# A change to a kernel

A Trainium2 kernel in raw Bass. Each change is traced through the code before it is run; then its result is given, and at the end why.

## The inputs

The reference program's inputs, by name, type and shape:

~~~text
x: float32 [32, 128, 128]
ctx_768: float32 [32, 77, 96]
g_xattn: float32 [1]
g_ffn: float32 [1]
L0_xattn_norm_g: float32 [128]
L0_xattn_norm_b: float32 [128]
L0_xattn_tnorm_g: float32 [96]
L0_xattn_tnorm_b: float32 [96]
L0_xattn_Wq: float32 [128, 128]
L0_xattn_bq: float32 [128]
L0_xattn_Wk: float32 [96, 128]
L0_xattn_bk: float32 [128]
L0_xattn_Wv: float32 [96, 128]
L0_xattn_bv: float32 [128]
L0_ffn_w_router: float32 [128, 8]
L0_ffn_w1: float32 [8, 128, 128]
L0_ffn_w2: float32 [8, 128, 128]
~~~

## The kernel

This version passes the check below. Parts that the changes do not touch are left out, as marked.

~~~python
from contextlib import ExitStack
import concourse.bass as bass
from concourse import mybir
ALU = mybir.AluOpType
ACT = mybir.ActivationFunctionType
AX = mybir.AxisListType
F32 = mybir.dt.float32
F32R = mybir.dt.float32r
U32 = mybir.dt.uint32
G = 4
CH = 4
SPLITS = 2
SLOTS = 4
EPS = 1e-5
def landed(s, par, dmas=1):
    return dmas * (8 * (s - par) + 16)
def at(steps, n, name):
    return len(steps) * n + steps.index(name) + 1
AB_USES = [
    (-1, "turn2"), (0, "s1c2"), (-1, "route2"), (0, "s1d2"), (0, "mT2"), (0, "s1a3"), (0, "s1b3"),
    (-1, "turn3"), (0, "s1c3"), (-1, "route3"), (0, "s1d3"), (1, "v"), (0, "mT3"),
    (1, "s1a0"), (1, "s1b0"),
# ... lines 23 to 27 left out
AB_SHIFT = {name: -shift for shift, name in AB_USES}
def ab_order(step, tiles):
    return [name for shift, name in AB_USES
            if 0 <= step + shift < tiles and (name, step + shift) not in (("q", 0), ("q", 1))]
STATS = ["ctx_stats", "x_stats", "ctx_moments", "x_moments"]
NORM = ["ctx_normed", "x_normed"]
NORM_P = ["cvar_eps", "crstd", "var_eps", "rstd"]
MAXP = ["hi", "lo"]
POST = ["recip", "scaled", "x1", "stats", "moments", "normed"]
LATE = ["top", "x_lo"]
POST_P = ["var_eps", "rstd"]
GATE = ["diff", "index", "den", "idx_f", "eq1", "eq2", "second", "both", "gates"]
def flamingo_kernel(nc, x, ctx, g_xattn, g_ffn, norm_g, norm_b, tnorm_g, tnorm_b,
                    Wq, bq, Wk, bk, Wv, bv, w_router, w1, w2, out):
    B, T, D = x.shape
    N, L = ctx.shape[1:]
    E = w_router.shape[1]
    H = 16
    HD = D // H
    S = B // G
    GT = G * T
    NP = N + 1
    J = CH
    QROWS = J * HD
    QR = 3 * QROWS
    Q_DMAS = 3
    K_HI_DMAS, K_LO_DMAS, K_SHARED = 2 * J, J, 2
    MR = QR + SPLITS * J
    NC = H // CH
    VC = 2 * HD
    VT = 2 * VC
    SCALE = float(HD) ** -0.5
    GATE_CUTS = (0, 2, 5, E)
# ... lines 61 to 63 left out
    out_v = out.rearrange("(s g) t d -> s t g d", g=G)
    gates_dram = nc.dram_tensor("gates_scratch", [2, E, G, T], F32, kind="Internal").ap()
    with ExitStack() as stack:
        def sb(name, shape, dt=F32):
            return stack.enter_context(nc.sbuf_tensor(name, shape, dt))
        def sem(name):
            return stack.enter_context(nc.semaphore(name))
        def sems(name, n):
            return [sem(f"{name}{i}") for i in range(n)]
# ... lines 73 to 89 left out
        CONSTS, ONES, WEIGHTS = 11, 3, 3
        HW_WEIGHTS = 18
        NG, NB_, BQ, BK, TG, TB, GX, GF, BQS = range(9)
        def col(i, n=128):
            return vec[0:n, i:i + 1]
# ... lines 95 to 115 left out
        mT = sb("mT", [SPLITS * H, 2, T], F32R)
        LR = NC
# ... lines 118 to 141 left out
        y_out = sb("y_out", [T, 2, G, D])
        def ps(name):
            return stack.enter_context(nc.psum_tensor(name, [128, 512], F32))
        bank_s2 = [ps("s2_0"), ps("s2_1")]
        bank_h = [ps("h_0"), ps("h_1")]
        bank_y = ps("y")
        bank_c = ps("c")
        bank_ab = [ps("ab_0"), ps("ab_1")]
# ... lines 150 to 154 left out
        ab_ready, ab_taken = sems("ab_ready", 2), sems("ab_taken", 2)
# ... lines 156 to 160 left out
        m_in = sems("m_in", G)
        s2_ready = sem("s2_ready")
        p_done, pv_done, o_taken, o_turned = sem("p_done"), sem("pv_done"), sem("o_taken"), sem("o_turned")
        post_d, post_p, late_d = sem("post_d"), sem("post_p"), sem("late_d")
# ... lines 165 to 167 left out
        xT_done, hi_k, hi_q, v_done = sem("xT_done"), sem("hi_k"), sem("hi_q"), sem("v_done")
        h_ready, u_done, hs_done, y_done = sem("h_ready"), sem("u_done"), sem("hs_done"), sem("y_done")
        y_added = sem("y_added")
        relu_done, y_weighed, den_inverted = sem("relu_done"), sem("y_weighed"), sem("den_inverted")
        stored = sems("stored", 2)
        gates_turned, gates_copied = sem("gates_turned"), sem("gates_copied")
        bias_turned, bias_in = sem("bias_turned"), sem("bias_in")
        q_rows, q_rows_hi, q_rows_made = sem("q_rows"), sem("q_rows_hi"), sem("q_rows_made")
        held_apart = sem("held_apart")
        block = stack.enter_context(nc.Block())
        def apart(eng):
            eng.sem_inc(held_apart, 1)
        def ab(s, name):
            step = s + AB_SHIFT[name]
            k = sum(len(ab_order(t, S)) for t in range(-2, step)) + ab_order(step, S).index(name)
            return k % 2, k // 2 + 1
        def steps(step):
            for i in range(-2, S + 2):
                step(i, i % 2)
        def ffn_units(i, j):
            return ((i - 2, 0, (i - 2, 3), (None, 4, 5)), (i - 2, 0, (i - 2, 5), (None, 6, 7)),
                    (i - 1, 1, (i - 2, 7), (None, 0, 1)), (i - 1, 1, (i - 1, 1), (None, 2, 3)))[j]
        def slots(i, par):
            def batch(t, b):
                t, d, b = t + b // G, (b // G) % 2, b % G
                return (t, par ^ d, b) if exists(t) else None
            for j in range(SLOTS):
                near = {k: batch(i, j + k) for k in range(-3, 4)}
                nxt = (i + 1, 1 - par) if exists(i + 1) else None
                third = (i + 2, par) if exists(i + 2) else None
                sf, d, (sp, ep), experts = ffn_units(i, j)
                held = (sp, sp % 2, ep) if exists(sp) else None
                ffn = (sf, par ^ d, held, experts if exists(sf) else (None,) * 3)
                yield j, near, nxt, third, ffn
        def exists(t):
            return 0 <= t < S
        def clear_values(eng, engine, par):
            engine.memset(vs[:, par], 0.0).then_inc(v_ones[par], 1)
            eng.wait_ge(v_ones[par], 1)
            for odd in range(2):
                k = VC * odd + HD
                engine.memset(vs[:, par].rearrange("n b (m o) k -> n o (b m) k", o=2)[:, odd, :, k:k + 1],
                              1.0).then_inc(v_ones[par], 1)
        def k_hi_landed(s, par):
            return landed(s, par, K_HI_DMAS) - 16 * K_SHARED
        def k_lo_landed(s, par):
            return landed(s, par, K_LO_DMAS) + 16 * K_SHARED
        def q_landed(s, par):
            return landed(s - 2, par, Q_DMAS)
        q_banks = [bank_h[0], bank_h[1], bank_y, bank_c]
        def last(t):
            return t == S - 1
        def spread(t):
            return exists(t) and not last(t)
        weigh_banks = [bank_y, bank_c, bank_s2[0], bank_s2[1]]
        @block.sync
        def _(sp):
            def load(s, par):
                sp.dma_start(ctx_sb[:, par], ctx_v[s]).then_inc(first_in[par], 16)
                sp.dma_start(x_sb[:, par], x_v[s]).then_inc(first_in[par], 16)
            def stack_k(s, par):
                if s >= 2:
                    sp.wait_ge(s2_ready, NC * G * (s - 1))
                    apart(sp)
                if s < 2:
                    sp.wait_ge(zeroed[par], 2)
                sp.wait_ge(hi_k, s + 1)
                for term in (0, 2):
                    for i in range(J):
# ... lines 237 to 253 left out
            def max_rows(s, par, j):
                bank, n = ab(s, f"mT{j}")
                sp.wait_ge(ab_taken[bank], n)
                sp.dma_start(qs[QR:MR, par, :, T * j:T * j + T].bitcast(F32),
                             mT[:, j % 2, :].bitcast(F32)).then_inc(m_in[j], 16)
            def spread_gates(s, par):
                sp.wait_ge(gates_copied, s + 1)
                sp.dma_start(gates_dram[par].rearrange("e b t -> (e b) t"), gatesT[:, :]).then_inc(g_stored[par], 16)
            def broadcast_gates(s, par, part):
                if part == 0:
                    sp.wait_ge(g_stored[par], landed(s, par))
                e0, e1 = GATE_CUTS[part], GATE_CUTS[part + 1]
                src = gates_dram[par, e0:e1].rearrange("e b t -> (e b t)").rearrange("(o n) -> o n", o=1)
                sp.dma_start(gb[:, par, e0:e1].rearrange("p e n -> p (e n)"),
                             src.broadcast_to([D, (e1 - e0) * GT])).then_inc(g_in[par][part], 16)
# ... lines 269 to 281 left out
            def unit_rows(par):
                sp.wait_ge(zeroed[par], 2)
                sp.wait_ge(ones_made, 1)
                for i in range(J):
                    r = QR + SPLITS * i
                    sp.dma_start(ks[r:r + SPLITS, par, :, i, :].bitcast(F32),
                                 ones[:, :].rearrange("p (o n) -> p o n", o=1).broadcast_to([SPLITS, NC, G * NP]))\
                        .then_inc(ones_in[par], 16)
            unit_rows(0)
            def step(i, par):
                for j, near, nxt, third, ffn in slots(i, par):
                    if near[2]:
                        max_rows(*near[2])
                    if j == 1 and spread(i - 1):
                        spread_gates(i - 1, 1 - par)
                        broadcast_gates(i - 1, 1 - par, 0)
                    if j == 2 and spread(i - 1):
                        broadcast_gates(i - 1, 1 - par, 1)
                        broadcast_gates(i - 1, 1 - par, 2)
                    if j == 3 and third:
                        stack_k(i + 2, par)
                        if i >= 0:
                            stack_q(i + 2, par, 0)
                            stack_q(i + 2, par, 1)
                        if i == -2:
                            unit_rows(1)
            steps(step)
            for par in range(2):
                sp.wait_ge(stored[par], 16 * (S // 2))
        @block.tensor
        def _(pe):
            def claim(s, name):
                bank, n = ab(s, name)
                if n > 1:
                    pe.wait_ge(ab_taken[bank], n - 1)
                return bank_ab[bank], ab_ready[bank]
            def transpose_ctx(s):
                pe.wait_ge(norm_d, at(NORM, s, "ctx_normed"))
                p, ready = claim(s, "ctxT")
                for b in range(G):
                    mm = nc.tensor.transpose(p[0:L, N * b:N * b + N], cn[:, b, :], ident[0:N, 0:N])
                mm.then_inc(ready, 1)
            def transpose_x(s):
                pe.wait_ge(norm_d, at(NORM, s, "x_normed"))
                p, ready = claim(s, "xT")
                for b in range(G):
                    mm = nc.tensor.transpose(p[:, T * b:T * b + T], xn[:, b, :], ident[:, :])
                mm.then_inc(ready, 1)
            def project_keys(s):
                bank, n = ab(s, "ctxT")
                pe.wait_ge(ab_taken[bank], n)
                if s == 0:
                    pe.wait_ge(w_made, 1)
                p, ready = claim(s, "k")
                nc.tensor.matmul(p[:, 0:G * N], wk[:, :], cnT[0:L, :], start=True, stop=True).then_inc(ready, 1)
            def project_queries(s):
                bank, n = ab(s, "xT")
                pe.wait_ge(ab_taken[bank], n)
                if s == 2:
                    pe.wait_ge(w_made, 6)
                p, ready = claim(s, "q")
                nc.tensor.matmul(p[:, :], wq[:, :], xnT[:, :], start=True, stop=True).then_inc(ready, 1)
            def keep_on(bank, n):
                for _ in range(n):
                    nc.tensor.matmul(bank[:, 0:2 * T].rearrange("p (o t) -> p o t", o=2), ident[:, :],
                                     ident[:, :].rearrange("p (o t) -> p o t", o=1).broadcast_to([128, 2, T]),
                                     start=True, stop=True)
# ... lines 349 to 365 left out
            def project_values(s):
# ... lines 367 to 369 left out
                for b in range(G):
                    mm = nc.tensor.matmul(p[0:N, D * b:D * b + D], cnT[:, N * b:N * b + N], wv[:, :],
                                          start=True, stop=True)
                mm.then_inc(ready, 1)
            def stacked(s, par):
                pe.wait_ge(k_stacked[par], k_hi_landed(s, par))
                pe.wait_ge(k_lo_stacked[par], k_lo_landed(s, par))
                if s >= 2:
                    pe.wait_ge(q_stacked[par], q_landed(s, par))
            def scores(s, par, j, c):
                if j == 0 and c == 0:
                    stacked(s, par)
                if j == 0 and s < 2:
                    pe.wait_ge(q_rows_made, NC * s + c + 1)
                p, ready = claim(s, f"s1{'abcd'[c]}{j}")
                nc.tensor.matmul(p[:, 0:J * NP].rearrange("t (i n) -> t i n", n=NP), qs[0:QR, par, c, T * j:T * j + T],
                                 ks[0:QR, par, c, :, NP * j:NP * j + NP], start=True, stop=True).then_inc(ready, 1)
            def max_turn(s, par, j):
                pe.wait_ge(max_d, at(MAXP, G * s + j, "lo"))
                p, ready = claim(s, f"mT{j}")
                apart(pe)
                nc.tensor.transpose(p[0:SPLITS * H, 0:T],
                                    m_parts[:, :, :, :].rearrange("t i a c -> t (i a c)").bitcast(F32),
                                    ident[:, :]).then_inc(ready, 1)
            def scoresT(s, par, j, c):
                if s < 2 and (j, c) == (0, 0):
                    pe.wait_ge(ones_in[par], 16 * J)
                if c == 0:
                    pe.wait_ge(m_in[j], 16 * s + 16)
                m = NC * (G * s + j) + c
                if m >= 2:
                    pe.wait_ge(p_done, m - 1)
                p = bank_s2[c % 2]
                for i in range(J):
                    mm = nc.tensor.matmul(p[0:N, T * i:T * i + T], ks[:, par, c, i, NP * j:NP * j + N],
                                          qs[:, par, c, T * j:T * j + T], start=True, stop=True)
                mm.then_inc(s2_ready, 1)
            def values(s, par, j, c):
                n = G * s + j
                m = NC * n + c
                if c == 0:
                    bank, k = ab(s, "v")
                    pe.wait_ge(v_done, s + 1)
                    pe.wait_ge(ab_taken[bank], k)
                    if s < 2 and j == 0:
                        pe.wait_ge(v_ones[par], ONES)
                    if n == 0:
                        pe.wait_ge(q_rows_made, 2 * NC)
                    if n > 0:
                        pe.wait_ge(o_taken, n)
                        pe.wait_ge(post_d, at(POST, n - 1, "scaled"))
                pe.wait_ge(p_done, m + 1)
                r = T * (c // 2)
                for i in range(J):
                    mm = nc.tensor.matmul(bank_c[VT * i:VT * i + VT, r:r + T], vs[:, par, j, NC * i + c, :],
                                          p32[:, c, T * i:T * i + T], start=(c == 0), stop=(c % 2 == 1),
                                          skip_group_check=True)
                mm.then_inc(pv_done, 1)
            def turn_heads(s, par, j):
                n = G * s + j
                pe.wait_ge(o_taken, n + 1)
                if n > 0:
                    pe.wait_ge(post_d, at(POST, n - 1, "scaled"))
                for r in range(2, 4):
                    mm = nc.tensor.transpose(bank_c[:, T * r:T * r + T], oT[:, T * r - 2 * T:T * r - T], ident[:, :])
                mm.then_inc(o_turned, 1)
            def turn(s, par, j):
                pe.wait_ge(post_d, at(POST, G * s + j, "normed"))
                p, ready = claim(s, f"turn{j}")
                nc.tensor.transpose(p[:, 0:T], xn2[:, :], ident[:, :]).then_inc(ready, 1)
            def route(s, par, j):
                if (s, j) == (0, 0):
                    pe.wait_ge(experts_in, 16 * 3)
                pe.wait_ge(xT_done, G * s + j + 1)
                p, ready = claim(s, f"route{j}")
                nc.tensor.matmul(p[:, 0:E], xT32[:, j % 2, :], wr[:, :], start=True, stop=True).then_inc(ready, 1)
            def gates_turn(s):
                pe.wait_ge(gate_d, at(GATE, s, "gates"))
                if s > 0:
                    pe.wait_ge(u_done, E * s - 1)
                nc.tensor.transpose(bank_h[0][0:G * E, 0:T], gates[:, :, :].rearrange("t e b -> t (e b)"),
                                    ident[:, :]).then_inc(gates_turned, 1)
            def hidden(s, par, e):
                if (s, e) == (0, 0):
                    pe.wait_ge(experts_made, 3)
                if e == 0:
                    pe.wait_ge(late_d, at(LATE, G * s + G - 1, "x_lo"))
                    pe.wait_ge(gates_copied, min(s + 1, S - 1))
                if last(s) and e >= 2:
                    pe.wait_ge(relu_done, e - 1)
                elif E * s + e >= 2:
                    pe.wait_ge(u_done, E * s + e - 1)
                p = bank_h[e % 2]
                nc.tensor.matmul(p[:, :], w1_lo[:, e, :], x_hi[:, par, :], start=True, stop=False)
                nc.tensor.matmul(p[:, :], w1_hi[:, e, :], x_lo[:, par, :], start=False, stop=False)
                nc.tensor.matmul(p[:, :], w1_hi[:, e, :], x_hi[:, par, :], start=False, stop=True).then_inc(h_ready, 1)
            def output(s, par, e):
                pe.wait_ge(hs_done, E * s + e + 1)
                if e == 0 and s > 0:
                    pe.wait_ge(y_added, s)
                for b in range(G):
                    mm = nc.tensor.matmul(bank_y[:, D * b:D * b + D], hs[:, e % 2, T * b:T * b + T], w2s[:, e, :],
                                          start=(e == 0 and b == 0), stop=(e == E - 1), skip_group_check=True)
                mm.then_inc(y_done, 1)
            def output_alone(s, par, e):
                pe.wait_ge(hs_done, E * s + e + 1)
                if e == 0:
                    pe.wait_ge(y_added, s)
                if e == 1:
                    pe.wait_ge(post_d, at(POST, G * s + G - 1, "scaled"))
                if e in (2, 3):
                    pe.wait_ge(p_done, NC * G * (s + 1))
                if e >= len(weigh_banks):
                    pe.wait_ge(y_weighed, e - len(weigh_banks) + 1)
                p = weigh_banks[e % len(weigh_banks)]
                for b in range(G):
                    mm = nc.tensor.matmul(p[:, D * b:D * b + D], hs[:, e % 2, T * b:T * b + T], w2s[:, e, :],
                                          start=True, stop=True)
                mm.then_inc(y_done, 1)
            pe.wait_ge(const_made, CONSTS)
            def step(i, par):
                for j, near, nxt, third, ffn in slots(i, par):
                    sf, pf, held, e = ffn
                    if near[-2]:
                        turn(*near[-2])
                    output_of = output_alone if last(sf) else output
                    if held:
                        (output_alone if last(held[0]) else output)(*held)
                    if near[2]:
                        scores(*near[2], 2)
                    if near[-1]:
                        values(*near[-1], 3)
                    if near[-2]:
                        route(*near[-2])
                    if near[2]:
# ... lines 505 to 522 left out
                        keep_on(bank_h[0], 2)
                    if near[2]:
                        max_turn(*near[2])
                    if near[0]:
                        values(*near[0], 0)
                    if j == 3 and third:
                        (project_queries if i >= 0 else project_query_rows)(third[0])
                    if e[2] is not None:
# ... lines 531 to 540 left out
                        keep_on(bank_s2[1], 4)
                    if near[1]:
                        scoresT(*near[1], 0)
                    if e[1] is not None:
                        output_of(sf, pf, e[1])
                    if near[3]:
                        scores(*near[3], 1)
                    if i == 0 or (i == 1 and j < 2):
                        keep_on(bank_h[1], 2 if i else 1)
                    if near[0]:
                        values(*near[0], 1)
                    if j == 2 and third:
                        transpose_x(third[0])
                    if near[0]:
                        values(*near[0], 2)
                    if j == 1 and spread(i - 1):
                        gates_turn(i - 1)
                    if i == -1 and j in (1, 2):
# ... lines 559 to 561 left out
        def _(act):
            def evacuate_xT(s):
                bank, n = ab(s, "xT")
                act.wait_ge(ab_ready[bank], n)
                nc.scalar.activation(xnT[:, :], bank_ab[bank][:, :], ACT.Identity, bias=col(NB_),
                                     scale=col(NG)).then_inc(ab_taken[bank], 1)
            def evacuate_ctxT(s):
                bank, n = ab(s, "ctxT")
                act.wait_ge(ab_ready[bank], n)
                nc.scalar.activation(cnT[0:L, :], bank_ab[bank][0:L, 0:G * N], ACT.Identity, bias=col(TB, L),
                                     scale=col(TG, L)).then_inc(ab_taken[bank], 1)
            def max_store(s, par, j):
                bank, k = ab(s, f"mT{j}")
                act.wait_ge(ab_ready[bank], k)
                if j >= 2:
                    act.wait_ge(m_in[j - 2], 16 * s + 16)
                elif s > 0:
                    act.wait_ge(m_in[j + 2], 16 * s)
                nc.scalar.activation(mT[:, j % 2, :], bank_ab[bank][0:SPLITS * H, 0:T],
                                     ACT.Copy).then_inc(ab_taken[bank], 1)
            def gate_rows(s):
                act.wait_ge(gates_turned, s + 1)
                nc.scalar.activation(gatesT[:, :], bank_h[0][0:G * E, 0:T], ACT.Copy).then_inc(gates_copied, 1)
            def evacuate_k(s, par):
                bank, n = ab(s, "k")
# ... lines 587 to 595 left out
            def evacuate_q(s, par):
                bank, n = ab(s, "q")
                act.wait_ge(ab_ready[bank], n)
                if s > 2:
                    act.wait_ge(q_stacked[1 - par], q_landed(s - 1, 1 - par))
                nc.scalar.activation(q_hi[:, :], bank_ab[bank][:, :], ACT.Identity,
                                     bias=col(BQS)).then_inc(hi_q, 1)
# ... lines 603 to 623 left out
            def evacuate_heads(s, par, j):
                act.wait_ge(pv_done, NC * (G * s + j) + NC)
                nc.scalar.activation(oT[:, :], bank_c[:, 0:2 * T], ACT.Copy).then_inc(o_taken, 1)
            def evacuate_turned(s, par, j):
                bank, n = ab(s, f"turn{j}")
                act.wait_ge(ab_ready[bank], n)
                nc.scalar.activation(xT32[:, j % 2, :], bank_ab[bank][:, 0:T], ACT.Copy).then_inc(xT_done, 1)
                nc.scalar.activation(x_hi[:, par, T * j:T * j + T], bank_ab[bank][:, 0:T],
                                     ACT.Copy).then_inc(ab_taken[bank], 1)
            def exponent(s, par, j, c):
                m = NC * (G * s + j) + c
                act.wait_ge(s2_ready, m + 1)
                if m >= LR:
                    act.wait_ge(pv_done, m - LR + 1)
                src = bank_s2[c % 2][0:N, :]
                nc.scalar.activation(p32[:, c, :], src, ACT.Exp).then_inc(p_done, 1)
            def square(s, e):
                n = E * s + e
                act.wait_ge(u_done, n + 1)
                if n >= 2:
                    act.wait_ge(y_done, n - 1)
                nc.scalar.activation(hs[:, e % 2, :], u[:, e % 2, :], ACT.Square).then_inc(hs_done, 1)
            def relu_square(s, e):
                n = E * s + e
                act.wait_ge(h_ready, n + 1)
                act.wait_ge(hs_done, n - 1)
                nc.scalar.activation(u[:, e % 2, :], bank_h[e % 2][:, :], ACT.Relu).then_inc(relu_done, 1)
                act.wait_ge(relu_done, e + 1)
                act.wait_ge(y_done, n - 1)
                nc.scalar.activation(hs[:, e % 2, :], u[:, e % 2, :], ACT.Square).then_inc(hs_done, 1)
            def prepare_experts():
                act.wait_ge(experts_in, 16 * 3)
                nc.scalar.activation(w1_hi[:, :, :], w1_in[:, :, :], ACT.Copy).then_inc(experts_made, 1)
                act.wait_ge(tanh_done, 1)
                nc.scalar.activation(w2s[:, :, :], w2s[:, :, :], ACT.Copy, scale=col(GF)).then_inc(experts_made, 1)
            def gate_exp(s):
                act.wait_ge(gate_d, at(GATE, s, "diff"))
                nc.scalar.activation(gt[:, 1, :], gt[:, 0, :], ACT.Exp).then_inc(gate_e, 1)
                nc.scalar.activation(gt[:, 2, :], gt[:, 0, :], ACT.Exp, scale=0.5).then_inc(gate_e, 1)
# ... lines 663 to 675 left out
            def step(i, par):
                for j, near, nxt, third, ffn in slots(i, par):
                    sf, pf, held, e = ffn
                    squared = relu_square if last(sf) else square
                    if near[-1]:
                        evacuate_heads(*near[-1])
                    if near[0]:
                        exponent(*near[0], 1)
                    if j == 1 and exists(i - 1):
                        gate_exp(i - 1)
                    if j == 3 and third:
                        evacuate_k(*third)
                    if j == 1 and nxt:
                        evacuate_v(*nxt)
                    if e[0] is not None:
                        squared(sf, e[0])
                    if near[2]:
                        max_store(*near[2])
                    if (i, j) == (-1, 2):
                        prepare_experts()
                    if near[0]:
                        exponent(*near[0], 2)
                    if e[1] is not None:
                        squared(sf, e[1])
                    if j == 3 and third:
                        (evacuate_q if i >= 0 else split_query_rows)(*third)
                    if j == 2 and third:
                        evacuate_ctxT(third[0])
                    if near[0]:
                        exponent(*near[0], 3)
                    if e[2] is not None:
                        squared(sf, e[2])
                    if j == 2 and third:
                        evacuate_xT(third[0])
                    if j == 1 and near[1]:
                        exponent(*near[1], 0)
                    if j == 1 and spread(i - 1):
                        gate_rows(i - 1)
                    if near[-1]:
                        evacuate_turned(*near[-1])
                    if j != 1 and near[1]:
                        exponent(*near[1], 0)
            steps(step)
        @block.vector
        def _(dve):
# ... lines 721 to 772 left out
            def low_queries(s, par):
                bank, n = ab(s, "q")
                dve.wait_ge(hi_q, s - 1)
                nc.vector.scalar_tensor_tensor(out=q_lo[:, :], in0=bank_ab[bank][:, :], scalar=col(BQS),
                                               in1=q_hi[:, :].bitcast(F32), op0=ALU.add,
                                               op1=ALU.subtract).then_inc(ab_taken[bank], 1)
                yield
# ... lines 780 to 832 left out
            def normalise2(s, par, j):
                n = G * s + j
                dve.wait_ge(post_p, at(POST_P, n, "rstd"))
                nc.vector.tensor_scalar(xn2[:, :], x1[:, s % 3, j, :], mv2[:, 0:1], rs2[:, 1:2], ALU.subtract,
                                        ALU.mult).then_inc(post_d, 1)
            def low_x(s, par, j):
                bank, k = ab(s, f"turn{j}")
                dve.wait_ge(ab_taken[bank], k)
                nc.vector.tensor_tensor(x_lo[:, par, T * j:T * j + T], xT32[:, j % 2, :],
                                        x_hi[:, par, T * j:T * j + T].bitcast(F32), ALU.subtract).then_inc(late_d, 1)
            def routed(s, par, j):
                n = G * s + j
                bank, k = ab(s, f"route{j}")
                dve.wait_ge(ab_ready[bank], k)
                apart(dve)
                nc.vector.max(top[:, j, :], bank_ab[bank][:, 0:E]).then_inc(late_d, 1)
                nc.vector.tensor_copy(logits[:, j, :], bank_ab[bank][:, 0:E]).then_inc(ab_taken[bank], 1)
# ... lines 850 to 893 left out
            def gated(s, par, e):
                n = E * s + e
                if e in GATE_CUTS:
                    dve.wait_ge(g_in[par][GATE_CUTS.index(e)], landed(s, par))
                dve.wait_ge(h_ready, n + 1)
                if n >= 2:
                    dve.wait_ge(hs_done, n - 1)
                nc.vector.scalar_tensor_tensor(out=u[:, e % 2, :], in0=bank_h[e % 2][:, :], scalar=0.0,
                                               in1=gb[:, par, e, :], op0=ALU.max, op1=ALU.mult).then_inc(u_done, 1)
            def weighed(s, par, e):
                p = weigh_banks[e % len(weigh_banks)]
                dve.wait_ge(y_done, E * s + e + 1)
                if e == 0:
                    dve.wait_ge(gate_d, at(GATE, s, "gates"))
                    dve.wait_ge(stored[par], landed(s - 2, par))
                else:
                    dve.wait_ge(y_weighed, e)
                for b in range(G):
                    ins = nc.vector.scalar_tensor_tensor(out=y_out[:, par, b, :], in0=p[:, D * b:D * b + D],
                                                         scalar=gates[:, e, b:b + 1],
                                                         in1=x1[:, s % 3, b, :] if e == 0 else y_out[:, par, b, :],
                                                         op0=ALU.mult, op1=ALU.add)
                ins.then_inc(y_weighed if e < E - 1 else y_added, 1)
            def finish(s, par):
                dve.wait_ge(y_done, E * s + E)
                if s >= 2:
                    dve.wait_ge(stored[par], landed(s - 2, par))
                nc.vector.tensor_tensor(y_out[:, par].rearrange("t b d -> t (b d)"),
                                        x1[:, s % 3].rearrange("t b d -> t (b d)"), bank_y[:, :],
                                        ALU.add).then_inc(y_added, 1)
            def chained(*stages):
                for stage in stages:
                    yield from stage
            tops = {}
            def tops_of(batch):
                if batch not in tops:
                    tops[batch] = maximum(*batch)
                return tops[batch]
            def take(stage, count=1):
                for _ in range(count):
                    next(stage, None)
# ... lines 935 to 955 left out
            def step(i, par):
                for j, near, nxt, third, ffn in slots(i, par):
# ... lines 958 to 981 left out
                    take(top_scores)
                    if held and last(held[0]):
                        weighed(*held)
                    if j == 2 and exists(i - 2) and not last(i - 2):
                        finish(i - 2, par)
                    if near[-2]:
                        routed(*near[-2])
                    take(top_scores)
# ... lines 990 to 995 left out
                    take(gating)
                    take(gating)
                    take(top_scores)
                    if e[0] is not None:
                        gated_or_weighed(sf, pf, e[0])
                    take(gating)
                    take(post)
                    take(top_scores)
                    take(post)
                    take(gating)
                    take(gating)
                    take(prepare, 4 if j == 2 else 1)
                    take(post)
                    if e[1] is not None:
                        gated_or_weighed(sf, pf, e[1])
                    take(prepare)
                    if e[2] is not None and not last(sf):
                        gated(sf, pf, e[2])
                    take(prepare)
# ... lines 1015 to 1019 left out
                    take(prepare)
                    if near[3]:
                        take(tops_of(near[3]))
                    if near[-1]:
                        normalise2(*near[-1])
                    take(prepare, 9)
            steps(step)
        @block.gpsimd
        def _(pool):
# ... lines 1029 to 1037 left out
            def rstd(s, par, j):
                n = G * s + j
                pool.wait_ge(post_d, at(POST, n, "moments"))
                apart(pool)
                nc.gpsimd.tensor_scalar(rs2[:, 0:1], mv2[:, 1:2], EPS, None, ALU.add).then_inc(post_p, 1)
                pool.wait_ge(post_p, at(POST_P, n, "var_eps"))
                nc.gpsimd.tensor_tensor(rs2[:, 1:2], rs2[:, 0:1], neg_half[:, 0:1], ALU.pow).then_inc(post_p, 1)
            def gate_roots(s):
                pool.wait_ge(gate_d, at(GATE, s, "den"))
                nc.gpsimd.tensor_tensor(gt[:, 4, :], gt[:, 3, :], neg_half[:, :], ALU.pow).then_inc(gate_p, 1)
            def load(s, par):
                pool.wait_ge(norm_d, at(NORM, s - 2, "x_normed"))
                apart(pool)
                pool.dma_start(ctx_sb[:, par], ctx_v[s]).then_inc(ctx_in[par], 16)
                pool.dma_start(x_sb[:, par], x_v[s]).then_inc(x_in[par], 16)
            def load_rows(s, par):
                if s >= 2:
                    pool.wait_ge(post_d, at(POST, G * (s - 2) + G - 1, "x1"))
                    apart(pool)
                pool.dma_start(x_res[:, par], x_v[s]).then_inc(res_in[par], 16)
            def stack_low_k(s, par):
                if s >= 2:
                    pool.wait_ge(s2_ready, NC * G * (s - 1))
                    apart(pool)
                if s < 2:
                    pool.wait_ge(zeroed[par], 2)
                bank, n = ab(s, "k")
                pool.wait_ge(ab_taken[bank], n)
                apart(pool)
                for i in range(J):
                    r = QROWS + HD * i
                    pool.dma_start(ks[r:r + HD, par, :, i, :].bitcast(F32),
                                   k_lo[QROWS * i:QROWS * i + QROWS].rearrange("p b n -> p (b n)").bitcast(F32))\
                        .then_inc(k_lo_stacked[par], 16)
                for i in range(K_SHARED if s < 2 else 0):
                    r = 2 * QROWS + HD * i
                    pool.dma_start(ks[r:r + HD, par, :, i, :].bitcast(F32),
                                   k_hi[QROWS * i:QROWS * i + QROWS].rearrange("p b n -> p (b n)").bitcast(F32))\
                        .then_inc(k_lo_stacked[par], 16)
            def low_experts():
                pool.wait_ge(experts_made, 1)
                nc.gpsimd.tensor_tensor(w1_lo[:, :, :], w1_in[:, :, :], w1_hi[:, :, :].bitcast(F32),
                                        ALU.subtract).then_inc(experts_made, 1)
            def store(s, par):
                pool.wait_ge(y_added, s + 1)
                apart(pool)
                pool.dma_start(out_v[s], y_out[:, par]).then_inc(stored[par], 16)
# ... lines 1085 to 1093 left out
            def step(i, par):
                for j, near, nxt, third, ffn in slots(i, par):
                    if (i, j) == (-1, 0):
                        nc.gpsimd.memset(ks[:, 1, 2:4].bitcast(F32), 0.0).then_inc(zeroed[1], 1)
                    if j == (0 if i == -1 else 2) and third:
                        norm_rstd(third[0], "ctx")
                        norm_rstd(third[0], "x")
                    if (i, j) == (-1, 0):
                        clear_values(pool, nc.gpsimd, 1)
                    if j == 1 and spread(i - 1):
                        gate_roots(i - 1)
                    if j == (2 if i == -1 else 0) and nxt:
                        load_rows(*nxt)
                    if (i, j) == (0, 0):
                        low_experts()
                    if near[-1]:
                        rstd(*near[-1])
                    if j == 3 and third:
                        stack_low_k(*third)
                    if j == (3 if i == -1 else 1) and i > -2 and exists(i + 3):
                        load(i + 3, 1 - par)
                    if j == 2 and exists(i - 2):
                        store(i - 2, par)
            steps(step)
_INS = ["x", "ctx_768", "g_xattn", "g_ffn", "L0_xattn_norm_g", "L0_xattn_norm_b", "L0_xattn_tnorm_g",
        "L0_xattn_tnorm_b", "L0_xattn_Wq", "L0_xattn_bq", "L0_xattn_Wk", "L0_xattn_bk", "L0_xattn_Wv",
        "L0_xattn_bv", "L0_ffn_w_router", "L0_ffn_w1", "L0_ffn_w2"]
def kernel(**inputs):
# ... lines 1122 to 1127 left out
    for name in _INS:
        a = _np.ascontiguousarray(inputs[name])
        arrays[f"in_{name}_dram"] = a
        args.append(nc.dram_tensor(f"in_{name}_dram", a.shape, _mybir.dt.from_np(a.dtype), kind="ExternalInput").ap())
    args.append(nc.dram_tensor("out_0_dram", tuple(inputs["x"].shape), _mybir.dt.float32, kind="ExternalOutput").ap())
# ... lines 1133 to 1136 left out
~~~

## The check

Each version is built for the chip and then run in the instruction-level simulator with its race detector on. The run must end, and the outputs must be finite and agree with the reference within bounds. A version can fail by a data race, a semaphore race, a deadlock, NaN or inf, wrong values, a read of memory that it has not written, or a refusal by the build. The simulator fills memory that was never written with NaN and refuses most reads of bytes that still belong to an earlier tile.

## Change 1, to the kernel above

~~~diff
--- before.py
+++ after.py
@@ -173,6 +173,7 @@
         gates_turned, gates_copied = sem("gates_turned"), sem("gates_copied")
         bias_turned, bias_in = sem("bias_turned"), sem("bias_in")
         q_rows, q_rows_hi, q_rows_made = sem("q_rows"), sem("q_rows_hi"), sem("q_rows_made")
+        last_weighed, last_stored = sem("last_weighed"), sem("last_stored")
         held_apart = sem("held_apart")
         block = stack.enter_context(nc.Block())
         def apart(eng):
@@ -219,7 +220,7 @@
             return t == S - 1
         def spread(t):
             return exists(t) and not last(t)
-        weigh_banks = [bank_y, bank_c, bank_s2[0], bank_s2[1]]
+        weigh_banks = [bank_c, bank_s2[0], bank_s2[1], bank_y]
         @block.sync
         def _(sp):
             def load(s, par):
@@ -306,13 +307,18 @@
                         if i == -2:
                             unit_rows(1)
             steps(step)
+            for half in range(2):
+                b = 2 * half
+                sp.wait_ge(last_weighed, half + 1)
+                sp.dma_start(out_v[S - 1][:, b:b + 2], y_out[:, (S - 1) % 2, b:b + 2]).then_inc(last_stored, 16)
             for par in range(2):
-                sp.wait_ge(stored[par], 16 * (S // 2))
+                sp.wait_ge(stored[par], 16 * (S // 2 - (par == (S - 1) % 2)))
+            sp.wait_ge(last_stored, 16 * 2)
         @block.tensor
         def _(pe):
-            def claim(s, name):
+            def claim(s, name, free=False):
                 bank, n = ab(s, name)
-                if n > 1:
+                if n > 1 and not free:
                     pe.wait_ge(ab_taken[bank], n - 1)
                 return bank_ab[bank], ab_ready[bank]
             def transpose_ctx(s):
@@ -386,8 +392,7 @@
                                  ks[0:QR, par, c, :, NP * j:NP * j + NP], start=True, stop=True).then_inc(ready, 1)
             def max_turn(s, par, j):
                 pe.wait_ge(max_d, at(MAXP, G * s + j, "lo"))
-                p, ready = claim(s, f"mT{j}")
-                apart(pe)
+                p, ready = claim(s, f"mT{j}", True)
                 nc.tensor.transpose(p[0:SPLITS * H, 0:T],
                                     m_parts[:, :, :, :].rearrange("t i a c -> t (i a c)").bitcast(F32),
                                     ident[:, :]).then_inc(ready, 1)
@@ -408,17 +413,18 @@
                 n = G * s + j
                 m = NC * n + c
                 if c == 0:
-                    bank, k = ab(s, "v")
-                    pe.wait_ge(v_done, s + 1)
-                    pe.wait_ge(ab_taken[bank], k)
+                    if j == 0:
+                        bank, k = ab(s, "v")
+                        pe.wait_ge(v_done, s + 1)
+                        pe.wait_ge(ab_taken[bank], k)
                     if s < 2 and j == 0:
                         pe.wait_ge(v_ones[par], ONES)
                     if n == 0:
                         pe.wait_ge(q_rows_made, 2 * NC)
                     if n > 0:
-                        pe.wait_ge(o_taken, n)
                         pe.wait_ge(post_d, at(POST, n - 1, "scaled"))
-                pe.wait_ge(p_done, m + 1)
+                if c == NC - 1 or n == G * S - 1:
+                    pe.wait_ge(p_done, m + 1)
                 r = T * (c // 2)
                 for i in range(J):
                     mm = nc.tensor.matmul(bank_c[VT * i:VT * i + VT, r:r + T], vs[:, par, j, NC * i + c, :],
@@ -428,45 +434,37 @@
             def turn_heads(s, par, j):
                 n = G * s + j
                 pe.wait_ge(o_taken, n + 1)
-                if n > 0:
-                    pe.wait_ge(post_d, at(POST, n - 1, "scaled"))
                 for r in range(2, 4):
                     mm = nc.tensor.transpose(bank_c[:, T * r:T * r + T], oT[:, T * r - 2 * T:T * r - T], ident[:, :])
                 mm.then_inc(o_turned, 1)
             def turn(s, par, j):
                 pe.wait_ge(post_d, at(POST, G * s + j, "normed"))
-                p, ready = claim(s, f"turn{j}")
+                p, ready = claim(s, f"turn{j}", 0 < s < S - 1)
                 nc.tensor.transpose(p[:, 0:T], xn2[:, :], ident[:, :]).then_inc(ready, 1)
             def route(s, par, j):
                 if (s, j) == (0, 0):
                     pe.wait_ge(experts_in, 16 * 3)
-                pe.wait_ge(xT_done, G * s + j + 1)
+                if last(s):
+                    pe.wait_ge(xT_done, G * s + j + 1)
                 p, ready = claim(s, f"route{j}")
                 nc.tensor.matmul(p[:, 0:E], xT32[:, j % 2, :], wr[:, :], start=True, stop=True).then_inc(ready, 1)
             def gates_turn(s):
                 pe.wait_ge(gate_d, at(GATE, s, "gates"))
-                if s > 0:
-                    pe.wait_ge(u_done, E * s - 1)
                 nc.tensor.transpose(bank_h[0][0:G * E, 0:T], gates[:, :, :].rearrange("t e b -> t (e b)"),
                                     ident[:, :]).then_inc(gates_turned, 1)
             def hidden(s, par, e):
                 if (s, e) == (0, 0):
                     pe.wait_ge(experts_made, 3)
-                if e == 0:
+                if e == 0 and last(s):
                     pe.wait_ge(late_d, at(LATE, G * s + G - 1, "x_lo"))
-                    pe.wait_ge(gates_copied, min(s + 1, S - 1))
-                if last(s) and e >= 2:
-                    pe.wait_ge(relu_done, e - 1)
-                elif E * s + e >= 2:
-                    pe.wait_ge(u_done, E * s + e - 1)
+                if e == 0 and not last(s):
+                    pe.wait_ge(gates_copied, s + 1)
                 p = bank_h[e % 2]
                 nc.tensor.matmul(p[:, :], w1_lo[:, e, :], x_hi[:, par, :], start=True, stop=False)
                 nc.tensor.matmul(p[:, :], w1_hi[:, e, :], x_lo[:, par, :], start=False, stop=False)
                 nc.tensor.matmul(p[:, :], w1_hi[:, e, :], x_hi[:, par, :], start=False, stop=True).then_inc(h_ready, 1)
             def output(s, par, e):
                 pe.wait_ge(hs_done, E * s + e + 1)
-                if e == 0 and s > 0:
-                    pe.wait_ge(y_added, s)
                 for b in range(G):
                     mm = nc.tensor.matmul(bank_y[:, D * b:D * b + D], hs[:, e % 2, T * b:T * b + T], w2s[:, e, :],
                                           start=(e == 0 and b == 0), stop=(e == E - 1), skip_group_check=True)
@@ -474,11 +472,11 @@
             def output_alone(s, par, e):
                 pe.wait_ge(hs_done, E * s + e + 1)
                 if e == 0:
+                    pe.wait_ge(post_d, at(POST, G * s + G - 1, "scaled"))
+                if e in (1, 2):
+                    pe.wait_ge(p_done, NC * G * (s + 1))
+                if e == 3:
                     pe.wait_ge(y_added, s)
-                if e == 1:
-                    pe.wait_ge(post_d, at(POST, G * s + G - 1, "scaled"))
-                if e in (2, 3):
-                    pe.wait_ge(p_done, NC * G * (s + 1))
                 if e >= len(weigh_banks):
                     pe.wait_ge(y_weighed, e - len(weigh_banks) + 1)
                 p = weigh_banks[e % len(weigh_banks)]
@@ -487,17 +485,42 @@
                                           start=True, stop=True)
                 mm.then_inc(y_done, 1)
             pe.wait_ge(const_made, CONSTS)
+            def closing(j, near, ffn):
+                sf, pf, held, e = ffn
+                if near[-1]:
+                    turn(*near[-2])
+                    values(*near[-1], 2)
+                    values(*near[-1], 3)
+                if e[1] is not None:
+                    hidden(sf, pf, e[1])
+                if held:
+                    (output_alone if last(held[0]) else output)(*held)
+                if near[-2] and not near[-1]:
+                    turn(*near[-2])
+                if near[-1]:
+                    route(*near[-2])
+                    turn_heads(*near[-1])
+                if e[2] is not None:
+                    hidden(sf, pf, e[2])
+                if near[-2] and not near[-1]:
+                    route(*near[-2])
+                if e[1] is not None:
+                    (output_alone if last(sf) else output)(sf, pf, e[1])
             def step(i, par):
                 for j, near, nxt, third, ffn in slots(i, par):
                     sf, pf, held, e = ffn
+                    output_of = output_alone if last(sf) else output
+                    if i >= S:
+                        closing(j, near, ffn)
+                        continue
                     if near[-2]:
                         turn(*near[-2])
-                    output_of = output_alone if last(sf) else output
                     if held:
                         (output_alone if last(held[0]) else output)(*held)
                     if near[2]:
                         scores(*near[2], 2)
                     if near[-1]:
+                        values(*near[-1], 2)
                         values(*near[-1], 3)
                     if near[-2]:
                         route(*near[-2])
@@ -523,8 +546,6 @@
                         keep_on(bank_h[0], 2)
                     if near[2]:
                         max_turn(*near[2])
-                    if near[0]:
-                        values(*near[0], 0)
                     if j == 3 and third:
                         (project_queries if i >= 0 else project_query_rows)(third[0])
                     if e[2] is not None:
@@ -541,18 +562,19 @@
                         keep_on(bank_s2[1], 4)
                     if near[1]:
                         scoresT(*near[1], 0)
-                    if e[1] is not None:
+                    if e[1] is not None and j != 2:
                         output_of(sf, pf, e[1])
                     if near[3]:
                         scores(*near[3], 1)
                     if i == 0 or (i == 1 and j < 2):
                         keep_on(bank_h[1], 2 if i else 1)
                     if near[0]:
+                        values(*near[0], 0)
                         values(*near[0], 1)
+                    if e[1] is not None and j == 2:
+                        output_of(sf, pf, e[1])
                     if j == 2 and third:
                         transpose_x(third[0])
-                    if near[0]:
-                        values(*near[0], 2)
                     if j == 1 and spread(i - 1):
                         gates_turn(i - 1)
                     if i == -1 and j in (1, 2):
@@ -573,10 +595,6 @@
             def max_store(s, par, j):
                 bank, k = ab(s, f"mT{j}")
                 act.wait_ge(ab_ready[bank], k)
-                if j >= 2:
-                    act.wait_ge(m_in[j - 2], 16 * s + 16)
-                elif s > 0:
-                    act.wait_ge(m_in[j + 2], 16 * s)
                 nc.scalar.activation(mT[:, j % 2, :], bank_ab[bank][0:SPLITS * H, 0:T],
                                      ACT.Copy).then_inc(ab_taken[bank], 1)
             def gate_rows(s):
@@ -633,15 +651,13 @@
             def exponent(s, par, j, c):
                 m = NC * (G * s + j) + c
                 act.wait_ge(s2_ready, m + 1)
-                if m >= LR:
+                if m >= LR and c == 0:
                     act.wait_ge(pv_done, m - LR + 1)
                 src = bank_s2[c % 2][0:N, :]
                 nc.scalar.activation(p32[:, c, :], src, ACT.Exp).then_inc(p_done, 1)
             def square(s, e):
                 n = E * s + e
                 act.wait_ge(u_done, n + 1)
-                if n >= 2:
-                    act.wait_ge(y_done, n - 1)
                 nc.scalar.activation(hs[:, e % 2, :], u[:, e % 2, :], ACT.Square).then_inc(hs_done, 1)
             def relu_square(s, e):
                 n = E * s + e
@@ -649,7 +665,6 @@
                 act.wait_ge(hs_done, n - 1)
                 nc.scalar.activation(u[:, e % 2, :], bank_h[e % 2][:, :], ACT.Relu).then_inc(relu_done, 1)
                 act.wait_ge(relu_done, e + 1)
-                act.wait_ge(y_done, n - 1)
                 nc.scalar.activation(hs[:, e % 2, :], u[:, e % 2, :], ACT.Square).then_inc(hs_done, 1)
             def prepare_experts():
                 act.wait_ge(experts_in, 16 * 3)
@@ -896,8 +911,6 @@
                 if e in GATE_CUTS:
                     dve.wait_ge(g_in[par][GATE_CUTS.index(e)], landed(s, par))
                 dve.wait_ge(h_ready, n + 1)
-                if n >= 2:
-                    dve.wait_ge(hs_done, n - 1)
                 nc.vector.scalar_tensor_tensor(out=u[:, e % 2, :], in0=bank_h[e % 2][:, :], scalar=0.0,
                                                in1=gb[:, par, e, :], op0=ALU.max, op1=ALU.mult).then_inc(u_done, 1)
             def weighed(s, par, e):
@@ -913,7 +926,10 @@
                                                          scalar=gates[:, e, b:b + 1],
                                                          in1=x1[:, s % 3, b, :] if e == 0 else y_out[:, par, b, :],
                                                          op0=ALU.mult, op1=ALU.add)
-                ins.then_inc(y_weighed if e < E - 1 else y_added, 1)
+                    if e == E - 1 and b % 2:
+                        ins.then_inc(last_weighed, 1)
+                if e < E - 1:
+                    ins.then_inc(y_weighed, 1)
             def finish(s, par):
                 dve.wait_ge(y_done, E * s + E)
                 if s >= 2:
@@ -982,8 +998,8 @@
                     take(top_scores)
                     if held and last(held[0]):
                         weighed(*held)
-                    if j == 2 and exists(i - 2) and not last(i - 2):
-                        finish(i - 2, par)
+                    if i >= S and near[-2] and not near[-1]:
+                        gated(sf, pf, e[1])
                     if near[-2]:
                         routed(*near[-2])
                     take(top_scores)
@@ -996,19 +1012,21 @@
                     take(gating)
                     take(gating)
                     take(top_scores)
-                    if e[0] is not None:
-                        gated_or_weighed(sf, pf, e[0])
+                    if j == 2 and exists(i - 2) and not last(i - 2):
+                        finish(i - 2, par)
                     take(gating)
                     take(post)
                     take(top_scores)
                     take(post)
                     take(gating)
                     take(gating)
-                    take(prepare, 4 if j == 2 else 1)
+                    take(prepare, 2 if j == 2 else 1)
                     take(post)
-                    if e[1] is not None:
+                    if e[1] is not None and not (i >= S and near[-2] and not near[-1]):
                         gated_or_weighed(sf, pf, e[1])
-                    take(prepare)
+                    take(prepare, 2 if j == 2 else 1)
+                    if i >= S and near[-1]:
+                        normalise2(*near[-1])
                     if e[2] is not None and not last(sf):
                         gated(sf, pf, e[2])
                     take(prepare)
@@ -1020,7 +1038,7 @@
                     take(prepare)
                     if near[3]:
                         take(tops_of(near[3]))
-                    if near[-1]:
+                    if near[-1] and i < S:
                         normalise2(*near[-1])
                     take(prepare, 9)
             steps(step)
@@ -1112,7 +1130,7 @@
                         stack_low_k(*third)
                     if j == (3 if i == -1 else 1) and i > -2 and exists(i + 3):
                         load(i + 3, 1 - par)
-                    if j == 2 and exists(i - 2):
+                    if j == 2 and exists(i - 2) and not last(i - 2):
                         store(i - 2, par)
             steps(step)
 _INS = ["x", "ctx_768", "g_xattn", "g_ffn", "L0_xattn_norm_g", "L0_xattn_norm_b", "L0_xattn_tnorm_g",
~~~

### Trace

1. Hunks in order.
- New semaphores `last_weighed`, `last_stored`. `weigh_banks` is rotated to c, s2_0, s2_1, y.
- SP stores the last tile in two halves; the final `stored` counts change.
- `claim` gains `free`, used by `max_turn` and by middle-tile `turn`.
- `values` loses `o_taken`, most `p_done` waits and the `v` waits for j>0. `turn_heads`, `route`, `gates_turn`, `hidden` and `output` lose waits.
- `output_alone` waits follow the rotation. `closing` reorders PE for i>=S. `values` 0 and 2 move; output at j=2 moves.
- ACT: `max_store` loses `m_in`; `exponent` keeps `pv_done` for c=0; `square` and `relu_square` lose `y_done`.
- DVE: `gated` loses `hs_done`; the last `weighed` increments `last_weighed`; `finish`, `gated` and `normalise2` move; `take(prepare)` counts change.
- Pool: the last `store` is dropped.

2. Final store. `weighed` for e=E-1 increments `last_weighed` after b=1 (1) and b=3 (2). SP waits 1, then stores `b 0:2`; waits 2, then `2:4`. DVE is strict FIFO, so both pieces are finished when sent. `stored[(S-1)%2]` now receives S/2-1 increments of 16, matching the new wait; `last_stored` reaches 32. `y_added` stops at S-1, and the only printed waits are `s+1` in `store` for s<=S-2 and `s` for the last tile. This balances.

3. Rotated banks. e=0 uses `bank_c` and waits for the last "scaled"; e=1,2 use `bank_s2` and wait for every `p_done`; e=3 uses `bank_y` and waits `y_added` S-1, set by `finish(S-2)`. e=4 returns to `bank_c` with `y_weighed` 1. Each bank has its guard.

4. Do `hidden` and `gated` still respect `bank_h`, `u` and `hs`? `e[0]` is always None, so the removed call did nothing. Slot j=0: held output 3, hidden 4 and 5, output 4; j=1: held 5, hidden 6, 7, output 6; j=2: held 7, hidden 0, 1, output 0; j=3: held 1, hidden 2, 3, output 2. Before `hidden(e)`, PE has passed `output(e-2)`, whose `hs_done` wait implies the reads of `bank_h[e%2]` and `u[e%2]` are complete. The positions of `hidden(e[1])` and part of the normal slot are left out, but output(e-2) is in the previous slot for that one. `square(e)` follows `h_ready(e)`, behind `output(e-2)`; matmuls complete in program order, so `hs` is free. For the last tile the relu reads are covered by the same chain.

5. `gates_turn(s)` writes `bank_h[0]` at the end of j=1, after output 6 of the previous tile. `hidden(s,0)` waits `gates_copied` s+1. The lost `x_lo` wait rests on `gates`, produced on DVE; the call of `low_x` is in left-out lines, so its position before the last gate stage is not visible.

6. `bank_y`: does `output(s,0)` overtake `finish(s-1)`? At step s+1, j=2, DVE issues `finish(i-2)` before `gated(s,0)` in the `e[1]` place. `output(s,0)` waits `hs_done`, hence `u_done`, hence the earlier DVE read. Ordered.

7. `values`. Batch n: c=0,1 run after `scoresT(n+1,0)`, which waits `p_done` 4(n+1)-1 = 4n+3, so exponents 0,1,2 are complete. c=2 comes in the next slot, still behind it; c=3 waits 4n+4. The last batch has no successor and waits for each. For n=0, `scoresT` of m=4 gives `p_done` 3. Good.

8. `bank_c`: `values(n,0)` waits "scaled" of n-1, which follows `turn_heads(n-1)` and thereby `o_taken` n. `turn_heads(n)` follows that same wait. Its start flag clears the bits in each 32-partition quadrant, so c=2 overwrites in its own columns as before; the transposes come only after c=3.

9. `p32`: exponent c=0 waits `pv_done` 4n-3, the release of `values(n-1,0)`. c=1..3 come after `evacuate_heads(n-1)`, which waits 4n. No cycle: `values(n-1,0)` stands behind `scoresT(n,0)`, not behind the exponent.

10. Free claims. Banks alternate. `mT2` follows `route2`, `s1d2`, so its bank was last read by `routed`; "lo" comes from DVE after s1d2's maximum, and `take(top_scores)` calls follow `routed`. `mT3` follows s1d3, v; "lo" covers s1d3. `turn3` follows s1a3, s1b3; `take(tops_of(near[3]))` precedes `normalise2`. The inner stages and the list entries of lines 23 to 27 are left out. `route3` follows turn3, s1c3, so its remaining claim wait gives `ab_taken` of turn3, after `xT_done`; the last tile lacks s1c and keeps the explicit wait.

11. `mT` buffer: `max_store(n)` overwrites the rows of n-2. `scoresT(n-2,0)` waits its `m_in` in slot n-3; `max_turn(n)` is in slot n-2, later on PE. The DMA has landed.

12. Moving `values(0,0)` also moves its `q_rows_made` 8 wait behind `keep_on(bank_h[1])` at (0,0). Could `keep_on` hit a bank still read for tile 1's query rows? ACT issues `split_query_rows` before exponent m=0, and `scoresT` m=4 waits `p_done` 3, before `keep_on`. DVE's share is drained by `take(prepare, 9)` at (-1,3) if nine suffice, and `max_turn(0,2)` waits for later DVE work. The generator contents are left out; the printed order is protective.

13. `closing`, i=S. j=0: turn2, values 2,3, hidden 4, output 3, route2, turn_heads, hidden 5, output 4. hidden 4 needs output 2 from (S-1,3): present. j=1: hidden 6, output 5, turn3, hidden 7, route3, output 6. ACT ends slot 0 blocked in `evacuate_turned(3)`; PE reaches turn3 after output 5, whose square ACT has already done. DVE slot 1 begins with `gated(6)`, matching hidden 6, then `routed`. The `e[1]` call is skipped once there, so no duplicate. No cycle.

14. `normalise2` at (S,0) moves before lines 1015 to 1019. It waits `rstd`, which needs "moments". Three `take(post)` calls are printed before it; others may sit in left-out lines. If a needed one sat after it, DVE would hang, but nothing printed shows that.

15. Weighing: no printed line yields a fault. The riskiest new access is the unguarded `bank_h`/`hs` reuse, closed by `pe.wait_ge(hs_done, E * s + e + 1)` in the output two experts earlier. Residual risk lies in the free PSUM claims and in step 14. The forecast is a pass.

Verdict before the run: it passes the check (chance of passing: 77 in 100).

### Result

The version failed with a data race.

~~~text
PsumBankConflict: PSUM bank conflict (core 0): PE WRITE(ab_0) and the earlier DVE READ(ab_0) both use PSUM bank 6, partitions 0-31, and nothing orders them: the earlier instruction is DVE instruction #243 and engine PE is only synchronized with DVE instructions through #242.
Prior Instruction I-4209 : DVE TensorReduce wait:S[ab_ready0]>=36 out=[dt.float32@negm_set+1:[[16, 128], [4, 4]]] in=[dt.float32@ab_0_set:[[512, 128], [78, 4], [1, 77]]] op=AluOpType.max axis=AxisListType.X negate=True  update:S[ab_taken0]++1
Current Instruction I-884 :  PE Matmult wait:S[post_d]>=36 out=[dt.float32@ab_0_set:[[512, 128], [1, 128]]] in=[dt.float32@ident_set:[[128, 128], [1, 128]], dt.float32@xn2_set:[[128, 128], [1, 128]]] start_tensor_calc=True stop_tensor_calc=True is_transpose=True tile_size=(128, 128) tile_position=(0, 0)  update:S[ab_ready0]++1
~~~

## Trying a fix

PE's transpose waits post_d>=36, which is at(POST, 5, "normed"): turn(1, par, 1). Its bank is ab_0. DVE's TensorReduce #243 still reads a score group there, and post_d covers DVE only through #242. In slot (1, 2), PE issues scores(*near[3], 1), which is s1b1 of tile 2, and then transpose_x; turn1 comes next. Two claims after s1b1, turn1 takes the same bank. DVE's take(tops_of(near[3])) before normalise2 likely reads only s1a1. The free argument of claim in turn removed the wait on ab_taken that covered s1b1. A repair can restore that wait for j == 1. In slots without xT last, turn follows s1a and s1b directly, so it takes the bank of s1a; turn3 shows this in AB_USES, and turn0 and turn2 likely match.

~~~diff
--- before.py
+++ after.py
@@ -440,5 +440,5 @@
             def turn(s, par, j):
                 pe.wait_ge(post_d, at(POST, G * s + j, "normed"))
-                p, ready = claim(s, f"turn{j}", 0 < s < S - 1)
+                p, ready = claim(s, f"turn{j}", 0 < s < S - 1 and j != 1)
                 nc.tensor.transpose(p[:, 0:T], xn2[:, :], ident[:, :]).then_inc(ready, 1)
             def route(s, par, j):
~~~

The claim for turn1 again waits for ab_taken of the previous use of its bank, so the reduce of s1b1 has finished before PE writes. That reduce needs only scores that PE has already issued, so the wait should not close a cycle. The other middle turns stay free and rest on the read of s1a before normalise2. A left-out entry between s1a2 and s1b2, or a fault later in the run that this one hid, is the remaining risk. Chance of passing: 80 in 100.

The patched version passed the check.

The run confirms that restoring the claim wait for `turn1` removes the race, and shows no second fault; the patched version was not run on a chip. The patch cures the fault and gives up the free claim of `turn1` in the middle tiles. For tile S-2 no `transpose_x` comes before `turn1`, so the wait may be more than needed there. The entries near turn0 and turn2 are in lines left out here, so that their bank is that of s1a remains inferred.

## Why change 1 failed

Claims alternate between two banks, so a bank's last use lies two claims earlier, and a write there needs an order after that use's last reader. The rule rests on the printed `k % 2` in `ab`. Before the change, `claim` waited for `ab_taken` whenever its bank had an earlier use (`n > 1`), and the reduce in the message itself increments that semaphore.

A chip would be exposed too: the Trainium skill's PSUM page says that a TensorE write against a VectorE read in one bank and quadrant raises `PSUM_COLLISION`, and that the read mostly gets wrong data. Whether the two overlap in time was not shown.

The trace in hindsight. Step 10 went wrong. It says "Banks alternate", then examines `mT2`, `mT3`, `turn3` and `route3`, and never `turn1`, although the change frees every `turn` of the middle tiles. The pattern of `turn3` was left to stand for the others.

The printed line `if j == 2 and third: transpose_x(third[0])` was the sign to look for: a conditional claim shifts the parity for the `turn` behind it, so the index had to be checked by itself.

Step 15 called the `bank_h`/`hs` reuse riskiest and mentioned the free PSUM claims only as residual risk; they held the fault. Step 14's possible hang did not show in the patched version, which keeps that `normalise2` move.

To carry over. When a claim on alternating PSUM banks drops its release wait, work out for every index, and around each conditional claim, which use came two claims earlier. Then check that the wait left in place covers that use's last reader, not a neighbouring stage.
